# A change to a kernel

A Trainium2 kernel in raw Bass. Each change is traced through the code before it is run; then its result is given, and at the end why.

## The inputs

The reference program's inputs, by name, type and shape:

~~~text
x: float32 [32, 64, 128]
ctx_1024: float32 [32, 64, 128]
mask_Bx1xS2_ik1: int32 [32, 1, 64]
L0_xattn_Wq: float32 [128, 128]
L0_xattn_bq: float32 [128]
L0_xattn_Wk: float32 [128, 128]
L0_xattn_bk: float32 [128]
L0_xattn_Wv: float32 [128, 128]
L0_xattn_bv: float32 [128]
L0_xattn_Wo: float32 [128, 128]
L0_xattn_bo: float32 [128]
L0_ffn_wg: float32 [128, 8]
L0_ffn_w1: float32 [8, 128, 512]
L0_ffn_b1: float32 [8, 512]
L0_ffn_w2: float32 [8, 512, 128]
L0_ffn_b2: float32 [8, 128]
L1_xattn_Wq: float32 [128, 128]
L1_xattn_bq: float32 [128]
L1_xattn_Wk: float32 [128, 128]
L1_xattn_bk: float32 [128]
L1_xattn_Wv: float32 [128, 128]
L1_xattn_bv: float32 [128]
L1_xattn_Wo: float32 [128, 128]
L1_xattn_bo: float32 [128]
L1_xattn_g0: float32 [128]
L1_xattn_beta0: float32 [128]
L1_ffn_W: float32 [32, 128, 128]
L1_ffn_b: float32 [32, 128]
L1_ffn_ids: int32 [8]
L1_ffn_weights: float32 [8]
~~~

## The kernel

This version passes the check below. Parts that the changes do not touch are left out, as marked.

~~~python
from contextlib import ExitStack
import numpy as np
import concourse.bass as bass
from concourse import mybir
F32 = mybir.dt.float32
BF16 = mybir.dt.bfloat16
I32 = mybir.dt.int32
ALU = mybir.AluOpType
ACT = mybir.ActivationFunctionType
AX = mybir.AxisListType.X
P = 128
SEQS, LEN, D = 32, 64, 128
TOKENS = SEQS * LEN
TILES = TOKENS // P
PER = 2
GROUPS = TILES // PER
GC = PER * P
NSEQ = PER * P // LEN
TOPK = int(np.log(LEN))
PAD = 68
EXPERTS, HID = 8, 512
HC = HID // P
# ... lines 23 to 28 stand in the diff
SCALE = float(1.0 / np.sqrt(np.float32(D)))
SENTINEL = -3e38
CHOSEN = 3e38
MASKED = -1e9
FOREIGN = -1e30
def dft_constants():
    t = np.arange(LEN)
    fwd = np.zeros((P, 2, 2, 32))
    c1 = np.zeros((2, 2, 32, 2, LEN))
    c2 = np.zeros((2, 2, 32, 2, LEN))
    for b in range(2):
        rows = slice(b * LEN, (b + 1) * LEN)
        for k in range(32):
# ... lines 42 to 48 left out
            if k:
                c2[0, b, k, b] = -w * sin
                c2[1, b, k, b] = w * sin
    fwd = fwd.reshape(P, P)
    turned = np.roll(fwd, -64, axis=1)
    return fwd, turned, c1.reshape(P, P), c2.reshape(P, P)
# ... lines 55 to 70 stand in the diff
    es = ExitStack()
    with es:
        def sb(name, shape, dt=F32):
            return es.enter_context(nc.sbuf_tensor(name, shape, dt))
        def pb(name):
# ... lines 76 to 82 stand in the diff
        fwd = cst[:, 128:256]
        turned = cst[:, 256:384]
# ... lines 85 to 103 stand in the diff
        wg_s = sb("wg_s", [P, EXPERTS])
        biasf = sb("biasf", [P, 4 * D])
        bhi = sb("bhi", [P, 4 * D], BF16)
        bmid = sb("bmid", [P, 4 * D], BF16)
        bres = sb("bres", [P, 4 * D])
        bias3 = sb("bias3", [P, 4 * D], BF16)
# ... lines 110 to 123 left out
        ctx_g = sb("ctx_g", [P, PER, D])
# ... lines 125 to 139 left out
        xh2_g = sb("xh2_g", [P, PER, D])
# ... lines 141 to 148 left out
        run_s = sb("run_s", [P, EXPERTS * 2 * TILES])
        where = sb("where", [P, EXPERTS, 2, TILES])
        prod = sb("prod", [P, EXPERTS, 2, TILES])
        pos = sb("pos", [P, 2, TILES])
# ... lines 153 to 162 stand in the diff
        cols35 = sb("cols35", [P, 35])
        b2_b = sb("b2_b", [P, EXPERTS, D])
        w1_g = sb("w1_g", [P, HID])
# ... lines 166 to 171 stand in the diff
        wv1 = sb("wv1", [P, D])
        wo1 = sb("wo1", [P, D])
        ctxT_g = sb("ctxT_g", [P, GC])
        vT_g = sb("vT_g", [P, GC])
        kT_all = sb("kT_all", [P, TILES, P])
        vw_all = sb("vw_all", [P, TILES, D])
        bo1_b = sb("bo1_b", [P, D])
        g0_b = sb("g0_b", [P, D])
        beta0_b = sb("beta0_b", [P, D])
        mask_i = sb("mask_i", [P, TILES, LEN], I32)
        live = sb("live", [P, TILES, P])
        penalty = sb("penalty", [P, TILES, P])
        ids_b = sb("ids_b", [P, PICKS], I32)
        w_b = sb("w_b", [P, PICKS])
        ids_c = sb("ids_c", [PICKS, 1], I32)
        w_c = sb("w_c", [PICKS, 1])
        w_rep = sb("w_rep", [P, P])
        b_sel = sb("b_sel", [P, D])
        a_idx = sb("a_idx", [P, PICKS], I32)
        a_rows = sb("a_rows", [P, PICKS, D])
        a_sum = sb("a_sum", [P, D])
        a_mat = sb("a_mat", [P, D])
# ... lines 194 to 206 left out
        ve3 = sb("ve3", [P, 3 * PER])
        rstd3 = sb("rstd3", [P, 3, PER])
        nmr3 = sb("nmr3", [P, 3, PER])
# ... lines 210 to 216 stand in the diff
        s_x_in1 = sem("s_x_in1")
        s_ctx_in0 = sem("s_ctx_in0")
        s_ctx_in1 = sem("s_ctx_in1")
        s_w0_in = sem("s_w0_in")
        s_wg_in = sem("s_wg_in")
        s_b0_in = sem("s_b0_in")
        s_w1_in = sem("s_w1_in")
        s_w2_in = sem("s_w2_in")
        s_rows_in = sem("s_rows_in")
        s_b2_in = sem("s_b2_in")
        s_l1w_in = sem("s_l1w_in")
        s_vec_in = sem("s_vec_in")
# ... lines 229 to 237 stand in the diff
        s_nmr1 = sem("s_nmr1")
        s_xh = sem("s_xh")
        s_dft = sem("s_dft")
        s_dft_ev = sem("s_dft_ev")
        s_proj = sem("s_proj")
        s_q_ev = sem("s_q_ev")
        s_qk = sem("s_qk")
        s_corr = sem("s_corr")
        s_corr_ev = sem("s_corr_ev")
# ... lines 247 to 254 left out
        s_agg = sem("s_agg")
        s_outp = sem("s_outp")
        s_x1 = sem("s_x1")
# ... lines 258 to 264 stand in the diff
        s_logit_ev = sem("s_logit_ev")
# ... lines 266 to 273 stand in the diff
        s_kp = sem("s_kp")
        s_kp_ev = sem("s_kp_ev")
        s_vw = sem("s_vw")
        s_vw_ev = sem("s_vw_ev")
        s_cT = sem("s_cT")
        s_cT_ev = sem("s_cT_ev")
        s_aidx = sem("s_aidx")
        s_ag = sem("s_ag")
        s_abg = sem("s_abg")
        s_asum = sem("s_asum")
        s_aT = sem("s_aT")
        s_aT_ev = sem("s_aT_ev")
        s_wrep = sem("s_wrep")
        s_xr_in = sem("s_xr_in")
        s_xrT = sem("s_xrT")
        s_xrT_ev = sem("s_xrT_ev")
        s_w1c = sem("s_w1c")
        s_f1 = sem("s_f1")
# ... lines 292 to 294 left out
        s_y_out = sem("s_y_out")
# ... lines 296 to 324 left out
        def tiles(t, g):
            return t[:, bass.ds(PER * g, PER), :]
# ... lines 327 to 329 left out
        LAST = GROUPS - 1
        def sweep(eng, step, lag, last=GROUPS):
            for j in range(lag + 1):
                step(j, j)
            with eng.Fori(lag + 1, last) as j:
                step(j, lag + 1)
            for j in range(last, GROUPS + lag):
                step(j, j)
        def on(k, lag):
            return lag <= k <= LAST + lag
# ... lines 340 to 352 stand in the diff
                sp.dma_start(rows35[32 + i:33 + i, :], b.unsqueeze(0)).then_inc(s_rows_in, 16)
# ... lines 354 to 385 stand in the diff
            pool.memset(b_sel[:], 0.0).then_inc(s_pset, 1)
            pool.memset(biasf[:], 0.0).then_inc(s_pset, 1)
# ... lines 388 to 440 stand in the diff
                for k in range(2):
                    t = PER * j + tile
                    pool.indirect_dma_start(out=y_all[:, t, k, :], out_offset=None, in_=ybuf,
                                            in_offset=bass.IndirectOffsetOnAxis(
                                                ap=from_slot[:, k, t:t + 1], axis=0)
                                            ).then_inc(g_in[parity], 16)
            def step(j, k):
# ... lines 448 to 458 left out
                if on(k, 0):
                    pool.tensor_tensor(tiles(x_all, j), tiles(x1_all, j),
                                       beta0_b[:].unsqueeze(1).to_broadcast([P, PER, D]), ALU.add).then_inc(s_x2b, 1)
            for tile in range(PER):
                gather(0, 0, tile)
            for j in range(GROUPS + 3):
# ... lines 465 to 490 stand in the diff
                                          ACT.Identity, bias=nmr1[:, bass.ds(PER * j + t, 1)],
                                          scale=rstd1[:, bass.ds(PER * j + t, 1)])
                last.then_inc(s_xh, 1)
            act.wait_ge(s_nmr1, 1)
            normalise(0)
            def step(j, k):
                if on(k, 0):
                    act.wait_ge(s_dft, j + 1)
# ... lines 499 to 503 left out
                    act.activation(cf_g[:, :, 128:192], cf[:, :, 0:64], ACT.Copy).then_inc(s_dft_ev, 1)
# ... lines 505 to 508 left out
                if on(k, 2):
# ... lines 510 to 512 left out
                    act.activation(sT_g[:], bank[4][:, 0:GC], ACT.Copy).then_inc(s_sT_ev, 1)
                if on(k, 4):
# ... lines 515 to 517 left out
                    act.activation(xT2_g[:], bank[7][:, 0:GC], ACT.Copy).then_inc(s_xT2_ev, 1)
                if on(k, 1):
# ... lines 520 to 522 left out
                    act.activation(corr_g[:, :, 0:LEN], bank[3][:, 0:GC].rearrange("p (s l) -> p s l", s=NSEQ),
                                   ACT.Copy).then_inc(s_corr_ev, 1)
                    act.wait_ge(s_maxed, j)
                    act.activation(exp_g[:], diff_g[:], ACT.Exp).then_inc(s_exped, 1)
                if on(k, 0):
                    act.wait_ge(s_proj, j + 1)
                    if k > 0:
                        act.wait_ge(s_qk, j)
                    for t in range(PER):
                        act.activation(q_g[:, t, :], bank[1 + t][:, 3 * D:4 * D], ACT.Copy)
                        act.activation(v_all[:, bass.ds(PER * j + t, 1), :], bank[1 + t][:, 0:D], ACT.Copy
                                       ).then_inc(s_q_ev, 1)
                if on(k, 4):
                    act.wait_ge(s_logit, j - 3)
                    act.activation(tiles(lg_all, j - 4),
                                   bank[7][:, GC:GC + PER * EXPERTS].rearrange("p (t e) -> p t e", t=PER),
                                   ACT.Copy).then_inc(s_logit_ev, 1)
            sweep(act, step, 4, LAST)
            act.wait_ge(s_cT, 1)
            act.activation(cols35[:], bank[0][:, 0:35], ACT.Copy).then_inc(s_cT_ev, 1)
# ... lines 543 to 563 stand in the diff
                    act.wait_ge(s_f1, HC * e)
                act.activation(xrT_g[:], bank[5][:, :], ACT.Copy).then_inc(s_xrT_ev, 1)
            def gelu(e, first=False):
                for c in range(HC):
                    act.wait_ge(s_f1, HC * e + c + 1)
                    if not first:
                        act.wait_ge(s_f2, e)
                    act.activation(h_g[:, c, :], bank[1 + c][:, :], ACT.Gelu,
                                   bias=cols35[:, bass.ds(HC * e + c, 1)]).then_inc(s_gelu, 1)
            evict_rows(0, first=True)
            gelu(0, first=True)
            evict_rows(1)
            with act.Fori(1, EXPERTS - 1) as e:
# ... lines 577 to 582 stand in the diff
                                          ACT.Identity, bias=nmr3[:, n, t:t + 1], scale=rstd3[:, n, t:t + 1])
                return last
            def step(j, k):
                if on(k, 2):
# ... lines 587 to 589 left out
                    act.activation(pT_g[:], bank[1][:, 0:GC], ACT.Copy).then_inc(s_pT_ev, 1)
                if on(k, 1):
# ... lines 592 to 594 left out
                    act.activation(xT3_g[:], bank[0][:, 0:GC], ACT.Copy).then_inc(s_xT3_ev, 1)
                if on(k, 4):
# ... lines 597 to 599 left out
                    act.activation(xT4_g[:], bank[5][:, 0:GC], ACT.Copy).then_inc(s_xT4_ev, 1)
# ... lines 601 to 618 left out
                if on(k, 1):
                    act.wait_ge(s_scr_max, j)
                    if k > 1:
                        act.wait_ge(s_o, j - 1)
                    for t in range(PER):
# ... lines 624 to 637 stand in the diff
                    pe.wait_ge(s_ctx_copied, j + 1)
                    if k > 0:
                        pe.wait_ge(s_dft_ev, j)
                    for t in range(PER):
                        pe.matmul(bank[0][:, t * P:(t + 1) * P], xh_g[:, t, :], fwd, start=True, stop=True)
                        last = pe.matmul(bank[0][:, GC + t * P:GC + (t + 1) * P], ctx_g[:, t, :], fwd,
                                         start=True, stop=True)
                    last.then_inc(s_dft, 1)
# ... lines 646 to 661 left out
                if on(k, 4):
                    pe.wait_ge(s_xh2, j - 3)
# ... lines 664 to 668 left out
                if on(k, 1):
                    pe.wait_ge(s_qk, j)
                    if k > 1:
                        pe.wait_ge(s_corr_ev, j - 1)
# ... lines 673 to 676 left out
                if on(k, 3):
                    pe.wait_ge(s_agg, j - 2)
                    for t in range(PER):
                        o = bank[6][:, GC + t * D:GC + (t + 1) * D]
                        pe.matmul(o, agg_g[:, 2 * t:2 * t + 2, :].rearrange("p s l -> p (s l)"), wo0[:],
                                  start=True, stop=False)
                        last = pe.matmul(o, at_all[:], bias3[:, 3 * D:4 * D], start=False, stop=True)
# ... lines 684 to 689 stand in the diff
                        pe.wait_ge(s_q_ev, PER * j)
                    for t in range(PER):
                        b = bank[1 + t]
                        pe.matmul(b[:, 0:2 * D], cf_g[:, t, 0:128], wv0k0[:], start=True, stop=False)
                        pe.matmul(b[:, 0:2 * D], at_dc[:], bias3[:, 0:2 * D], start=False, stop=True)
# ... lines 695 to 706 left out
                if on(k, 2):
# ... lines 708 to 711 left out
                    for h, basis in enumerate((fwd, turned)):
                        last = pe.matmul(spec[:, :, h, :], basis, sT_g[:].rearrange("p (t d) -> p t d", t=PER),
                                         start=True, stop=True)
                    last.then_inc(s_spec, 1)
            sweep(pe, step, 4)
# ... lines 717 to 758 stand in the diff
                    last = pe.transpose(bank[5][:, c * P:(c + 1) * P], xr_g[:, c, :], ident)
                last.then_inc(s_xrT, 1)
            def expert(e, turn=True, first=False):
                pe.wait_ge(s_xrT_ev, e + 1)
                pe.wait_ge(s_w1c, e + 1)
                for c in range(HC):
                    if not first:
                        pe.wait_ge(s_gelu, HC * (e - 1) + c + 1)
                    pe.matmul(bank[1 + c][:, :], w1_g[:, c * P:(c + 1) * P], xrT_g[:], start=True, stop=True
                              ).then_inc(s_f1, 1)
# ... lines 769 to 772 left out
                for c in range(HC):
                    pe.wait_ge(s_gelu, HC * e + c + 1)
# ... lines 775 to 779 left out
            pe.wait_ge(s_vw_ev, GROUPS)
            pe.wait_ge(s_w2_in, 16)
            turn_rows(0, first=True)
            expert(0, first=True)
# ... lines 784 to 789 stand in the diff
                    if k > 2:
                        pe.wait_ge(s_pT_ev, j - 2)
                    for t in range(PER):
                        last = pe.transpose(bank[1][:, t * P:(t + 1) * P], p_g[:, t, :], ident)
# ... lines 794 to 817 left out
                if on(k, 1):
# ... lines 819 to 821 left out
                    pe.matmul(bank[2][:, 0:GC], wq1[:], xT3_g[:], start=True, stop=True).then_inc(s_qp, 1)
# ... lines 823 to 831 left out
                if on(k, 1):
# ... lines 833 to 835 left out
                    for t in range(PER):
                        last = pe.matmul(bank[7][:, t * P:(t + 1) * P], qT_g[:, t * P:(t + 1) * P],
                                         kT_all[:, bass.ds(PER * (j - 1) + t, 1), :].rearrange("p a d -> p (a d)"),
                                         start=True, stop=True)
                    last.then_inc(s_scr, 1)
            pe.wait_ge(s_aT_ev, 1)
# ... lines 842 to 847 stand in the diff
            v.memset(mv3[:], 0.0)
            v.memset(rstd3[:], 0.0)
            v.drain()
            for r in (0, 32, 64):
# ... lines 852 to 878 stand in the diff
                v.drain()
                for t in range(cols.start, cols.stop):
# ... lines 881 to 896 stand in the diff
                    last.then_inc(s_xh2, 1)
                if on(k, 3):
# ... lines 899 to 902 left out
                    v.tensor_tensor(agg_g[:], bank[6][:, 0:GC].rearrange("p (s l) -> p s l", s=NSEQ),
                                    rs.to_broadcast([P, NSEQ, LEN]), ALU.mult).then_inc(s_agg, 1)
                if on(k, 1):
                    v.wait_ge(s_corr_ev, j)
# ... lines 907 to 910 left out
                    first = top[:, :, 0:1]
                    v.tensor_tensor(diff_g[:, :, 0:LEN], corr_g[:, :, 0:LEN], first.to_broadcast([P, NSEQ, LEN]),
                                    ALU.subtract)
                    v.tensor_tensor(diff_g[:, :, LEN:LEN + TOPK], top[:, :, 0:TOPK],
                                    first.to_broadcast([P, NSEQ, TOPK]), ALU.subtract).then_inc(s_maxed, 1)
                if on(k, 3):
                    v.wait_ge(s_outp, j - 2)
                    v.tensor_tensor(tiles(x1_all, j - 3), bank[6][:, GC:2 * GC].rearrange("p (t d) -> p t d", t=PER),
                                    tiles(x_all, j - 3), ALU.add).then_inc(s_x1, 1)
# ... lines 920 to 942 left out
                if on(k, 3):
                    v.tensor_scalar(ve2[:], mv2[:, :, 1], EPS, None, ALU.add).then_inc(s_var2, 1)
                if on(k, 1):
                    v.reciprocal(rs_all[:, bass.ds(j - 1, 1), :], ssum[:])
                if on(k, 0):
                    v.wait_ge(s_proj, j + 1)
                    v.wait_ge(s_q_ev, PER * (j + 1))
# ... lines 950 to 954 left out
                    last.then_inc(s_qk, 1)
# ... lines 956 to 965 left out
            v.wait_ge(s_logit_ev, GROUPS)
            v.tensor_reduce(col[:, 0, :], lg_all[:], AX, ALU.max)
            v.drain()
            v.tensor_tensor(sc_a[:], lg_all[:], whole(col[:, 0, :]), ALU.subtract).then_inc(s_lg_exp, 1)
# ... lines 970 to 1019 left out
            v.tensor_scalar(keep[:], pos[:], float(CAP), None, ALU.is_lt)
            v.drain()
            v.tensor_tensor(gate[:], gate[:], keep[:], ALU.mult)
            v.tensor_tensor(tmp2[:], pos[:], keep[:], ALU.mult)
# ... lines 1024 to 1041 stand in the diff
                v.drain()
                last = v.scalar_tensor_tensor(out=a_sum[:], in0=a_rows[:, i, :], scalar=w_b[:, i:i + 1], in1=a_sum[:],
                                              op0=ALU.mult, op1=ALU.add)
            last.then_inc(s_asum, 1)
            v.wait_ge(s_mask_in, 32)
            for b in range(2):
                rows, mine, other = slice(b * LEN, (b + 1) * LEN), slice(b * LEN, (b + 1) * LEN),                     slice((1 - b) * LEN, (2 - b) * LEN)
# ... lines 1049 to 1052 left out
            for b in range(2):
                rows, mine = slice(b * LEN, (b + 1) * LEN), slice(b * LEN, (b + 1) * LEN)
# ... lines 1055 to 1057 left out
            def expert_out(e, first=False):
                v.wait_ge(s_f2, e + 1)
                if not first:
# ... lines 1061 to 1069 stand in the diff
            def step(j, k):
                if on(k, 3):
                    for t in range(PER):
                        v.scalar_tensor_tensor(out=t_g[:, t, :], in0=o_g[:, t, :], scalar=mv3[:, 1, t, 0:1],
                                               in1=g0_b[:], op0=ALU.subtract, op1=ALU.mult)
# ... lines 1075 to 1120 left out
                if on(k, 4):
# ... lines 1122 to 1124 left out
                    v.tensor_tensor(fin_g[:], bank[3][:, 0:GC].rearrange("p (t d) -> p t d", t=PER),
                                    tiles(x_all, j - 4), ALU.add).then_inc(s_fin, 1)
# ... lines 1127 to 1132 left out
                if k < GROUPS + 3:
                    v.wait_ge(s_rstd3_ok, j + 1)
                    v.scalar_tensor_tensor(out=nmr3[:], in0=mv3[:, :, :, 0], scalar=-1.0, in1=rstd3[:],
                                           op0=ALU.mult, op1=ALU.mult).then_inc(s_nmr3, 1)
                if on(k, 1):
# ... lines 1138 to 1140 left out
                    v.tensor_scalar(nmax[:], nmax[:], -1.0, None, ALU.mult).then_inc(s_scr_max, 1)
# ... lines 1142 to 1162 left out
~~~

## The check

Each version is built for the chip and then run in the instruction-level simulator with its race detector on. The run must end, and the outputs must be finite and agree with the reference within bounds. A version can fail by a data race, a semaphore race, a deadlock, NaN or inf, wrong values, a read of memory that it has not written, or a refusal by the build. The simulator fills memory that was never written with NaN and refuses most reads of bytes that still belong to an earlier tile.

## Change 1, to the kernel above

~~~diff
--- before.py
+++ after.py
@@ -23,6 +23,8 @@
 CAP = -(-2 * TOKENS // EXPERTS)
 SLOTS = EXPERTS * CAP
 SC = CAP // P
+CHUNKS = EXPERTS * SC
+MARKS = 8
 ADAPTERS, PICKS = 32, 8
 EPS = 1e-5
 GATE_EPS = 1e-9
@@ -55,16 +57,17 @@
 def constants():
     fwd, turned, c1, c2 = dft_constants()
     before = np.triu(np.ones((P, P)), 1)
-    seq = np.arange(P) // LEN
-    foreign = np.where(seq[:, None] == seq[None, :], 0.0, FOREIGN)
+    count = np.broadcast_to(np.arange(P), (P, P))
     small = np.zeros((P, P))
     small[:, 0:8] = np.arange(8)[None, :] * CAP
     small[:, 8:16] = 8 - np.arange(8)[None, :]
     small[:, 16] = np.arange(P)
     small[:, 32:48] = -0.5
+    small[:, 17] = 1 + np.arange(P)
+    small[:, 48:64] = np.arange(TILES)[None, :]
     seg = np.ones((P, EXPERTS, 2 * TILES))
     seg[:, :, 0] = 0.0
-    return np.concatenate([np.eye(P), fwd, turned, c1, c2, before, foreign, small, seg.reshape(P, -1)],
+    return np.concatenate([np.eye(P), fwd, turned, c1, c2, before, count, small, seg.reshape(P, -1)],
                           axis=1).astype(np.float32)
 def build(nc, x, ctx, mask, Wq0, bq0, Wk0, bk0, Wv0, bv0, Wo0, bo0, wg, w1, b1, w2, b2,
           Wq1, bq1, Wk1, bk1, Wv1, bv1, Wo1, bo1, g0, beta0, WA, bA, ids, weights, consts, out):
@@ -76,7 +79,7 @@
             return es.enter_context(nc.psum_tensor(name, [P, 512], F32))
         def sem(name):
             return es.enter_context(nc.semaphore(name))
-        xbuf = nc.dram_tensor("expert_rows_in", [SLOTS, D], F32, kind="Internal").ap()
+        xbuf = nc.dram_tensor("expert_rows_in", [1 + TOKENS, D], F32, kind="Internal").ap()
         ybuf = nc.dram_tensor("expert_rows_out", [SLOTS, D], F32, kind="Internal").ap()
         cst = sb("cst", [P, 8 * P + EXPERTS * 2 * TILES])
         ident = cst[:, 0:128]
@@ -85,19 +88,20 @@
         c1 = cst[:, 384:512]
         c2 = cst[:, 512:640]
         before = cst[:, 640:768]
-        foreign = cst[:, 768:896]
+        count = cst[:, 768:896]
         small = cst[:, 896:1024]
         slot0 = small[:, 0:8]
         prio = small[:, 8:16]
         lane = small[:, 16:17]
         neghalf = small[:, 32:48]
+        lane1 = small[:, 17:18]
+        tile_no = small[:, 48:64]
         segment = cst[:, 1024:1024 + 2 * TILES * EXPERTS]
         x_all = sb("x_all", [P, TILES, D])
         ctx_all = sb("ctx_all", [P, TILES, D])
         x1_all = sb("x1_all", [P, TILES, D])
         y_all = sb("y_all", [P, TILES, 2, D])
         v_all = y_all[:, :, 0, :]
-        xh2_all = y_all[:, :, 1, :]
         wv0k0 = sb("wv0k0", [P, 2 * D])
         wq0 = sb("wq0", [P, D])
         wo0 = sb("wo0", [P, D])
@@ -153,10 +157,16 @@
         base = sb("base", [P, 2, TILES])
         keep = sb("keep", [P, 2, TILES])
         tmp2 = sb("tmp2", [P, 2, TILES])
-        to_slot = sb("to_slot", [P, 2, TILES], I32)
         from_slot = sb("from_slot", [P, 2, TILES], I32)
         gate = sb("gate", [P, 2, TILES])
-        zeros = sb("zeros", [P, 1024])
+        chunk = sb("chunk", [P, 2, TILES])
+        place = sb("place", [P, 2, TILES])
+        count16 = sb("count16", [P, P], BF16)
+        hot_chunk = sb("hot_chunk", [P, 2 * TILES, CHUNKS], BF16)
+        hot_id = sb("hot_id", [P, 2 * TILES, 2, CHUNKS], BF16)
+        ids_f = sb("ids_f", [P, CHUNKS])
+        row_of = sb("row_of", [P, CHUNKS], I32)
+        zeros = sb("zeros", [1, D])
         w1_all = sb("w1_all", [P, EXPERTS, HID])
         w2_all = sb("w2_all", [P, EXPERTS, HC, D])
         rows35 = sb("rows35", [35, P])
@@ -166,6 +176,7 @@
         xr_g = sb("xr_g", [P, SC, D])
         xrT_g = sb("xrT_g", [P, CAP])
         h_g = sb("h_g", [P, HC, CAP])
+        hot_place = h_g[:].rearrange("p c s -> p (c s)").bitcast(BF16).rearrange("p (i q) -> p i q", q=P)
         y_g = sb("y_g", [P, SC, D])
         wq1 = sb("wq1", [P, D])
         wk1 = sb("wk1", [P, D])
@@ -210,7 +221,7 @@
         xh4_g = sb("xh4_g", [P, PER, D])
         xT4_g = sb("xT4_g", [P, GC])
         fin_g = sb("fin_g", [P, PER, D])
-        warm = sb("warm", [P, 1])
+        warm = sb("warm", [P, 2])
         bank = [pb(f"bank{i}") for i in range(8)]
         s_c_in = sem("s_c_in")
         s_x_in0 = sem("s_x_in0")
@@ -229,9 +240,14 @@
         s_mask_in = sem("s_mask_in")
         s_ad_in = sem("s_ad_in")
         s_zf_out = sem("s_zf_out")
+        s_warm = sem("s_warm")
+        s_xh2_out = sem("s_xh2_out")
+        s_split = sem("s_split")
+        s_marked = sem("s_marked")
+        s_table = sem("s_table")
+        s_row_of = sem("s_row_of")
         s_pset = sem("s_pset")
         s_bset = sem("s_bset")
-        s_zset = sem("s_zset")
         s_ctx_copied = sem("s_ctx_copied")
         s_var1 = sem("s_var1")
         s_rstd1 = sem("s_rstd1")
@@ -258,7 +274,6 @@
         s_var2 = sem("s_var2")
         s_rstd2_ok = sem("s_rstd2_ok")
         s_xh2 = sem("s_xh2")
-        s_xh2_kept = sem("s_xh2_kept")
         s_xT2 = sem("s_xT2")
         s_xT2_ev = sem("s_xT2_ev")
         s_logit = sem("s_logit")
@@ -266,8 +281,6 @@
         s_lg_exp = sem("s_lg_exp")
         s_onehot = sem("s_onehot")
         s_counted = sem("s_counted")
-        s_slots = sem("s_slots")
-        s_scat = sem("s_scat")
         s_ctx2 = sem("s_ctx2")
         s_ctxT = sem("s_ctxT")
         s_ctxT_ev = sem("s_ctxT_ev")
@@ -340,13 +353,17 @@
         @block.sync
         def _(sp):
             xv, cv = tokens_of(x), tokens_of(ctx)
+            sp.dma_start(x_all[:, 0:4], xv[:, 0:4]).then_inc(s_x_in0, 16)
             sp.dma_start(cst[:], consts).then_inc(s_c_in, 16)
-            sp.dma_start(x_all[:, 0:4], xv[:, 0:4]).then_inc(s_x_in0, 16)
             sp.dma_start(ctx_all[:, 0:4], cv[:, 0:4]).then_inc(s_ctx_in0, 16)
             for w, dst in ((Wv0, wv0k0[:, 0:D]), (Wk0, wv0k0[:, D:2 * D]), (Wq0, wq0[:]), (Wo0, wo0[:])):
                 sp.dma_start(dst, w).then_inc(s_w0_in, 16)
             sp.dma_start(x_all[:, 4:16], xv[:, 4:16]).then_inc(s_x_in1, 16)
             sp.dma_start(ctx_all[:, 4:16], cv[:, 4:16]).then_inc(s_ctx_in1, 16)
+            sp.dma_start(ids_b[:], ids.partition_broadcast(P)).then_inc(s_ad_in, 16)
+            sp.dma_start(w_b[:], weights.partition_broadcast(P)).then_inc(s_ad_in, 16)
+            sp.dma_start(ids_c[:], ids.unsqueeze(1)).then_inc(s_ad_in, 16)
+            sp.dma_start(w_c[:], weights.unsqueeze(1)).then_inc(s_ad_in, 16)
             sp.dma_start(wg_s[:], wg).then_inc(s_wg_in, 16)
             sp.dma_start(rows35[0:32, :], b1.rearrange("e (c h) -> (e c) h", c=HC)).then_inc(s_rows_in, 16)
             for i, b in enumerate((bq1, bk1, bv1)):
@@ -354,32 +371,33 @@
             for w, dst in ((Wq1, wq1), (Wk1, wk1), (Wv1, wv1), (Wo1, wo1)):
                 sp.dma_start(dst[:], w).then_inc(s_l1w_in, 16)
             sp.dma_start(w1_all[:], w1.rearrange("e d h -> d e h")).then_inc(s_w1_in, 16)
+            sp.wait_ge(s_pset, 7)
+            sp.dma_start(xbuf[0:1, :], zeros[:]).then_inc(s_zf_out, 16)
             sp.dma_start(w2_all[:], w2.rearrange("e (c h) d -> h e c d", c=HC)).then_inc(s_w2_in, 16)
             sp.dma_start(b2_b[:].rearrange("p e d -> p (e d)"),
                          b2.rearrange("e d -> (e d)").partition_broadcast(P)).then_inc(s_b2_in, 16)
-            sp.wait_ge(s_scat, 16 * 2 * TILES)
-            def load_rows(e, first=False):
-                if not first:
-                    sp.wait_ge(s_xrT, e)
-                sp.dma_start(xr_g[:], xbuf[bass.ds(e * CAP, CAP), :].rearrange("(p c) d -> p c d", c=SC)
-                             ).then_inc(s_xr_in, 16)
-            def store_rows(e):
+            for v, dst in ((bo1, bo1_b), (g0, g0_b), (beta0, beta0_b)):
+                sp.dma_start(dst[:], v.partition_broadcast(P)).then_inc(s_vec_in, 16)
+            for b in range(2):
+                src = mask.rearrange("(t b) a l -> b (a t) l", b=2)[b]
+                sp.dma_start(mask_i[b * LEN:(b + 1) * LEN, :, :],
+                             src.partition_broadcast(LEN)).then_inc(s_mask_in, 16)
+            rows = xbuf[1:1 + TOKENS, :].rearrange("(t p) d -> p t d", p=P)
+            with sp.Fori(0, GROUPS) as j:
+                sp.wait_ge(s_xh2, j + 1)
+                sp.dma_start(tiles(rows, j), xh2_g[:]).then_inc(s_xh2_out, 16)
+            with sp.Fori(0, EXPERTS) as e:
                 sp.wait_ge(s_y, e + 1)
-                sp.dma_start(ybuf[bass.ds(e * CAP, CAP), :].rearrange("(p c) d -> p c d", c=SC), y_g[:]
+                sp.dma_start(ybuf[bass.ds(e * CAP, CAP), :].rearrange("(c p) d -> p c d", c=SC), y_g[:]
                              ).then_inc(s_y_out, 16)
-            load_rows(0, first=True)
-            load_rows(1)
-            with sp.Fori(2, EXPERTS) as e:
-                load_rows(e)
-                store_rows(e - 2)
-            store_rows(EXPERTS - 2)
-            store_rows(EXPERTS - 1)
             ov = tokens_of(out)
             with sp.Fori(0, GROUPS) as g:
                 sp.wait_ge(s_fin, g + 1)
                 sp.dma_start(tiles(ov, g), fin_g[:]).then_inc(s_out_done, 16)
             sp.wait_ge(s_out_done, 16 * GROUPS)
-            sp.wait_ge(s_zf_out, 64)
+            sp.wait_ge(s_zf_out, 16)
+            sp.wait_ge(s_xh2_out, 16 * GROUPS)
+            sp.wait_ge(s_y_out, 16 * EXPERTS)
         @block.gpsimd
         def _(pool):
             pool.memset(bias3[:], 0.0).then_inc(s_pset, 1)
@@ -388,53 +406,55 @@
             pool.memset(top[:], SENTINEL).then_inc(s_pset, 1)
             pool.memset(corr_g[:], SENTINEL).then_inc(s_pset, 1)
             pool.memset(ones16[:], 1.0).then_inc(s_pset, 1)
-            pool.memset(zeros[:], 0.0).then_inc(s_zset, 1)
+            pool.memset(zeros[:], 0.0).then_inc(s_pset, 1)
             pool.wait_ge(s_c_in, 16)
             def copy_ctx(j):
                 if isinstance(j, int) and j in (0, 2):
                     pool.wait_ge(s_ctx_in0 if j == 0 else s_ctx_in1, 16)
                 pool.tensor_copy(ctx_g[:], tiles(ctx_all, j)).then_inc(s_ctx_copied, 1)
-            copy_ctx(0)
-            for part in range(2):
+            def deviation(part):
                 cols = slice(4 * part, 4 + 12 * part)
                 pool.wait_ge(s_var1, part + 1)
                 pool.tensor_tensor(rstd1[:, cols], ve1[:, cols], neghalf[:, cols], ALU.pow).then_inc(s_rstd1, 1)
+            deviation(0)
+            copy_ctx(0)
+            deviation(1)
             def step(j, k):
-                if on(k, 4):
-                    pool.wait_ge(s_xh2, j - 3)
-                    pool.tensor_copy(tiles(xh2_all, j - 4), xh2_g[:]).then_inc(s_xh2_kept, 1)
                 if k < LAST:
                     pool.wait_ge(s_dft, j + 1)
                     copy_ctx(j + 1)
                 if on(k, 3):
                     pool.wait_ge(s_var2, j - 2)
                     pool.tensor_tensor(rstd2[:], ve2[:], neghalf[:, 0:PER], ALU.pow).then_inc(s_rstd2_ok, 1)
-            sweep(pool, step, 4, LAST)
-            pool.wait_ge(s_ad_in, 64)
-            pool.wait_ge(s_aidx, 1)
-            for i in range(PICKS):
-                pool.indirect_dma_start(out=a_rows[:, i, :], out_offset=None, in_=WA.rearrange("a o d -> (a o) d"),
-                                        in_offset=bass.IndirectOffsetOnAxis(ap=a_idx[:, i:i + 1], axis=0)
-                                        ).then_inc(s_ag, 16)
-            pool.indirect_dma_start(out=b_sel[0:PICKS, :], out_offset=None, in_=bA,
-                                    in_offset=bass.IndirectOffsetOnAxis(ap=ids_c[:], axis=0)).then_inc(s_abg, 16)
-            pool.wait_ge(s_slots, 1)
-            pool.wait_ge(s_zf_out, 64)
-            pool.wait_ge(s_xh2_kept, GROUPS)
-            for k in range(2):
-                for t in range(TILES):
-                    pool.indirect_dma_start(out=xbuf, in_=xh2_all[:, t, :], in_offset=None,
-                                            out_offset=bass.IndirectOffsetOnAxis(ap=to_slot[:, k, t:t + 1], axis=0),
-                                            bounds_check=SLOTS - 1, oob_is_err=False).then_inc(s_scat, 16)
-            pool.wait_ge(s_w1_in, 16)
-            def first_layer(e, first=False):
-                if not first:
-                    pool.wait_ge(s_f1, HC * e)
-                pool.tensor_copy(w1_g[:], w1_all[:, bass.ds(e, 1), :].rearrange("p a h -> p (a h)")
-                                 ).then_inc(s_w1c, 1)
-            first_layer(0, first=True)
-            with pool.Fori(1, EXPERTS) as e:
-                first_layer(e)
+                if isinstance(k, int) and k < 3:
+                    if k == 0:
+                        pool.wait_ge(s_ad_in, 64)
+                        pool.wait_ge(s_aidx, 1)
+                        pool.indirect_dma_start(out=b_sel[0:PICKS, :], out_offset=None, in_=bA,
+                                                in_offset=bass.IndirectOffsetOnAxis(ap=ids_c[:], axis=0)
+                                                ).then_inc(s_abg, 16)
+                    for i in range(3 * k, min(3 * k + 3, PICKS)):
+                        pool.indirect_dma_start(out=a_rows[:, i, :], out_offset=None,
+                                                in_=WA.rearrange("a o d -> (a o) d"),
+                                                in_offset=bass.IndirectOffsetOnAxis(ap=a_idx[:, i:i + 1], axis=0)
+                                                ).then_inc(s_ag, 16)
+            sweep(pool, step, 3, LAST)
+            pool.wait_ge(s_dft, GROUPS)
+            pool.tensor_copy(ctx_g[:], tiles(ctx_all, 0)).then_inc(s_ctx2, 1)
+            with pool.Fori(1, GROUPS) as j:
+                pool.wait_ge(s_ctxT, j)
+                pool.tensor_copy(ctx_g[:], tiles(ctx_all, j)).then_inc(s_ctx2, 1)
+            pool.wait_ge(s_row_of, 1)
+            pool.wait_ge(s_zf_out, 16)
+            pool.wait_ge(s_xh2_out, 16 * GROUPS)
+            for e in range(EXPERTS):
+                if e > 0:
+                    pool.wait_ge(s_xrT, e)
+                for c in range(SC):
+                    pool.indirect_dma_start(out=xr_g[:, c, :], out_offset=None, in_=xbuf,
+                                            in_offset=bass.IndirectOffsetOnAxis(
+                                                ap=row_of[:, e * SC + c:e * SC + c + 1], axis=0)
+                                            ).then_inc(s_xr_in, 16)
             pool.wait_ge(s_vec_in, 48)
             pool.wait_ge(s_y_out, 16 * EXPERTS)
             def gather(j, parity, tile):
@@ -465,26 +485,12 @@
                 step(j, j)
         @block.scalar
         def _(act):
+            act.wait_ge(s_pset, 3)
             for i, b in enumerate((bv0, bk0, bq0, bo0)):
-                if i == 0:
-                    act.wait_ge(s_pset, 3)
                 act.dma_start(biasf[0:65:32, i * D:(i + 1) * D], b.partition_broadcast(3)).then_inc(s_b0_in, 16)
-            for v, dst in ((bo1, bo1_b), (g0, g0_b), (beta0, beta0_b)):
-                act.dma_start(dst[:], v.partition_broadcast(P)).then_inc(s_vec_in, 16)
-            act.dma_start(ids_b[:], ids.partition_broadcast(P)).then_inc(s_ad_in, 16)
-            act.dma_start(w_b[:], weights.partition_broadcast(P)).then_inc(s_ad_in, 16)
-            act.dma_start(ids_c[:], ids.unsqueeze(1)).then_inc(s_ad_in, 16)
-            act.dma_start(w_c[:], weights.unsqueeze(1)).then_inc(s_ad_in, 16)
-            for b in range(2):
-                src = mask.rearrange("(t b) a l -> b (a t) l", b=2)[b]
-                act.dma_start(mask_i[b * LEN:(b + 1) * LEN, :, :],
-                              src.partition_broadcast(LEN)).then_inc(s_mask_in, 16)
-            act.wait_ge(s_zset, 1)
-            for i in range(4):
-                act.dma_start(xbuf[i * 1024:(i + 1) * 1024, :].rearrange("(p r) d -> p (r d)", p=P), zeros[:]
-                              ).then_inc(s_zf_out, 16)
-            act.activation(warm[:], zeros[:, 0:1], ACT.Exp)
-            act.wait_ge(s_pset, 6)
+            act.wait_ge(s_warm, 1)
+            act.activation(warm[:, 0:1], warm[:, 1:2], ACT.Exp)
+            act.wait_ge(s_pset, 7)
             def normalise(j):
                 for t in range(PER):
                     last = act.activation(xh_g[:, t, :], x_all[:, bass.ds(PER * j + t, 1), :].rearrange("p a d -> p (a d)"),
@@ -543,21 +549,23 @@
             act.wait_ge(s_lg_exp, 1)
             act.activation(sc_b[:], sc_a[:], ACT.Exp).then_inc(s_lg_exp, 1)
             act.wait_ge(s_cT_ev, 1)
-            def keys_values(j):
-                act.wait_ge(s_ctxT, j + 1)
-                act.activation(ctxT_g[:], bank[1][:, 0:GC], ACT.Copy).then_inc(s_ctxT_ev, 1)
-                act.wait_ge(s_kp, j + 1)
-                act.activation(tiles(kT_all, j), bank[2][:, 0:GC].rearrange("p (t k) -> p t k", t=PER), ACT.Identity,
-                               bias=cols35[:, 33:34])
-                act.activation(vT_g[:], bank[2][:, GC:2 * GC], ACT.Identity,
-                               bias=cols35[:, 34:35]).then_inc(s_kp_ev, 1)
-                act.wait_ge(s_vw, j + 1)
-                act.activation(tiles(vw_all, j), bank[3][:, 0:GC].rearrange("p (t d) -> p t d", t=PER), ACT.Copy
-                               ).then_inc(s_vw_ev, 1)
-            with act.Fori(0, GROUPS) as j:
-                keys_values(j)
-            act.wait_ge(s_aT, 1)
-            act.activation(a_mat[:], bank[0][:, 128:256], ACT.Copy).then_inc(s_aT_ev, 1)
+            def keys_values(j, k):
+                if on(k, 0):
+                    act.wait_ge(s_ctxT, j + 1)
+                    if k > 0:
+                        act.wait_ge(s_kp, j)
+                    act.activation(ctxT_g[:], bank[1][:, 0:GC], ACT.Copy).then_inc(s_ctxT_ev, 1)
+                if on(k, 2):
+                    act.wait_ge(s_vw, j - 1)
+                    act.activation(tiles(vw_all, j - 2), bank[3][:, 0:GC].rearrange("p (t d) -> p t d", t=PER),
+                                   ACT.Copy).then_inc(s_vw_ev, 1)
+                if on(k, 1):
+                    act.wait_ge(s_kp, j)
+                    act.activation(tiles(kT_all, j - 1), bank[2][:, 0:GC].rearrange("p (t k) -> p t k", t=PER),
+                                   ACT.Identity, bias=cols35[:, 33:34])
+                    act.activation(vT_g[:], bank[2][:, GC:2 * GC], ACT.Identity,
+                                   bias=cols35[:, 34:35]).then_inc(s_kp_ev, 1)
+            sweep(act, keys_values, 2)
             def evict_rows(e, first=False):
                 act.wait_ge(s_xrT, e + 1)
                 if not first:
@@ -577,6 +585,8 @@
                 gelu(e)
                 evict_rows(e + 1)
             gelu(EXPERTS - 1)
+            act.wait_ge(s_aT, 1)
+            act.activation(a_mat[:], bank[0][:, 128:256], ACT.Copy).then_inc(s_aT_ev, 1)
             def normalise(dst, src, g, n):
                 for t in range(PER):
                     last = act.activation(dst[:, t, :], src[:, bass.ds(PER * g + t, 1), :].rearrange("p a d -> p (a d)"),
@@ -624,14 +634,13 @@
                         last = act.activation(p_g[:, t, :], sc_g[:, t, :], ACT.Exp, bias=nmax[:, t:t + 1],
                                               accum_out=psums[:, t:t + 1])
                     last.then_inc(s_p_ok, 1)
-            act.activation(warm[:], zeros[:, 0:1], ACT.Exp)
+            act.activation(warm[:, 0:1], warm[:, 1:2], ACT.Exp)
             sweep(act, step, 4)
         @block.tensor
         def _(pe):
             pe.wait_ge(s_c_in, 16)
             pe.wait_ge(s_w0_in, 64)
-            pe.wait_ge(s_bset, 1)
-            pe.wait_ge(s_pset, 6)
+            pe.wait_ge(s_pset, 7)
             def step(j, k):
                 if on(k, 0):
                     pe.wait_ge(s_xh, j + 1)
@@ -684,6 +693,8 @@
                     last.then_inc(s_outp, 1)
                 if on(k, 0):
                     pe.wait_ge(s_dft_ev, j + 1)
+                    if k == 0:
+                        pe.wait_ge(s_bset, 1)
                     if k > 0:
                         pe.wait_ge(s_qk, j)
                     if k > 0:
@@ -717,42 +728,49 @@
             pe.wait_ge(s_rows_in, 64)
             pe.wait_ge(s_dft_ev, GROUPS)
             pe.transpose(bank[0][:, 0:35], rows35[:], ident[0:35, 0:35]).then_inc(s_cT, 1)
+            pe.wait_ge(s_l1w_in, 64)
+            pe.wait_ge(s_q_ev, PER * GROUPS)
+            pe.wait_ge(s_qk, GROUPS)
+            pe.wait_ge(s_corr_ev, GROUPS)
+            def keys_values(j, k):
+                if on(k, 0):
+                    pe.wait_ge(s_ctx2, j + 1)
+                    if k > 0:
+                        pe.wait_ge(s_ctxT_ev, j)
+                    for t in range(PER):
+                        last = pe.transpose(bank[1][:, t * P:(t + 1) * P], ctx_g[:, t, :], ident)
+                    last.then_inc(s_ctxT, 1)
+                if on(k, 2):
+                    pe.wait_ge(s_kp_ev, j - 1)
+                    if k > 2:
+                        pe.wait_ge(s_vw_ev, j - 2)
+                    for t in range(PER):
+                        last = pe.matmul(bank[3][:, t * D:(t + 1) * D], vT_g[:, t * P:(t + 1) * P], wo1[:],
+                                         start=True, stop=True)
+                    last.then_inc(s_vw, 1)
+                if on(k, 1):
+                    pe.wait_ge(s_ctxT_ev, j)
+                    if k > 1:
+                        pe.wait_ge(s_kp_ev, j - 1)
+                    pe.matmul(bank[2][:, 0:GC], wk1[:], ctxT_g[:], start=True, stop=True)
+                    pe.matmul(bank[2][:, GC:2 * GC], wv1[:], ctxT_g[:], start=True, stop=True).then_inc(s_kp, 1)
+            for j in range(4):
+                keys_values(j, j)
             pe.wait_ge(s_onehot, 1)
             pe.matmul(bank[7][:, 0:256], before16[:], hot16[:].rearrange("p e k t -> p (e k t)"), start=True, stop=True)
             pe.matmul(bank[7][:, 256:512], ones16[:], hot16[:].rearrange("p e k t -> p (e k t)"),
                       start=True, stop=True).then_inc(s_counted, 1)
-            pe.wait_ge(s_l1w_in, 64)
-            pe.wait_ge(s_q_ev, PER * GROUPS)
-            pe.wait_ge(s_qk, GROUPS)
-            pe.wait_ge(s_corr_ev, GROUPS)
-            def keys_values(j, first=False):
-                pe.wait_ge(s_ctx2, j + 1)
-                if not first:
-                    pe.wait_ge(s_ctxT_ev, j)
-                for t in range(PER):
-                    last = pe.transpose(bank[1][:, t * P:(t + 1) * P], ctx_g[:, t, :], ident)
-                last.then_inc(s_ctxT, 1)
-                pe.wait_ge(s_ctxT_ev, j + 1)
-                if not first:
-                    pe.wait_ge(s_kp_ev, j)
-                pe.matmul(bank[2][:, 0:GC], wk1[:], ctxT_g[:], start=True, stop=True)
-                pe.matmul(bank[2][:, GC:2 * GC], wv1[:], ctxT_g[:], start=True, stop=True).then_inc(s_kp, 1)
-                pe.wait_ge(s_kp_ev, j + 1)
-                if not first:
-                    pe.wait_ge(s_vw_ev, j)
-                for t in range(PER):
-                    last = pe.matmul(bank[3][:, t * D:(t + 1) * D], vT_g[:, t * P:(t + 1) * P], wo1[:],
-                                     start=True, stop=True)
-                last.then_inc(s_vw, 1)
-            keys_values(0, True)
-            with pe.Fori(1, GROUPS) as j:
-                keys_values(j)
-            pe.wait_ge(s_asum, 1)
-            pe.wait_ge(s_wrep, 1)
-            pe.wait_ge(s_abg, 16)
-            pe.transpose(bank[0][:, 128:256], a_sum[:], ident).then_inc(s_aT, 1)
+            for j in range(4, GROUPS + 2):
+                keys_values(j, j)
+            for i in range(2 * TILES):
+                if i % MARKS == 0:
+                    pe.wait_ge(s_marked, i // MARKS + 1)
+                last = pe.matmul(bank[6][:, 0:2 * CHUNKS], hot_place[:, i, :],
+                                 hot_id[:, i, :, :].rearrange("p h c -> p (h c)"),
+                                 start=(i == 0), stop=(i == 2 * TILES - 1))
+            last.then_inc(s_table, 1)
             def turn_rows(e, first=False):
-                pe.wait_ge(s_xr_in, 16 * (e + 1))
+                pe.wait_ge(s_xr_in, 16 * SC * (e + 1))
                 if not first:
                     pe.wait_ge(s_xrT_ev, e)
                 for c in range(SC):
@@ -784,6 +802,10 @@
             with pe.Fori(1, EXPERTS - 1) as e:
                 expert(e)
             expert(EXPERTS - 1, turn=False)
+            pe.wait_ge(s_asum, 1)
+            pe.wait_ge(s_wrep, 1)
+            pe.wait_ge(s_abg, 16)
+            pe.transpose(bank[0][:, 128:256], a_sum[:], ident).then_inc(s_aT, 1)
             def step(j, k):
                 if on(k, 2):
                     pe.wait_ge(s_p_ok, j - 1)
@@ -842,6 +864,7 @@
             sweep(pe, step, 4)
         @block.vector
         def _(v):
+            v.memset(warm[:], 0.0).then_inc(s_warm, 1)
             v.memset(at_dc[:], 0.0)
             v.memset(at_all[:], 0.0)
             v.memset(w_rep[:], 0.0)
@@ -852,27 +875,9 @@
                 v.memset(at_all[r:r + 1, :], 1.0)
                 v.memset(at_dc[r:r + 1, 0:1], float(LEN))
                 v.memset(at_dc[r:r + 1, 32:33], float(LEN))
-            v.wait_ge(s_pset, 6)
-            v.wait_ge(s_b0_in, 64)
-            v.tensor_copy(bhi[:], biasf[:])
-            v.drain()
-            v.tensor_tensor(bres[:], biasf[:], bhi[:], ALU.subtract)
-            v.drain()
-            v.tensor_copy(bmid[:], bres[:])
-            v.drain()
-            v.tensor_tensor(bres[:], bres[:], bmid[:], ALU.subtract)
-            v.tensor_copy(bias3[0:1, :], bhi[0:1, :])
-            v.tensor_copy(bias3[32:33, :], bmid[32:33, :])
-            v.drain()
-            v.tensor_copy(bias3[64:65, :], bres[64:65, :]).then_inc(s_bset, 1)
-            v.wait_ge(s_c_in, 16)
-            v.wait_ge(s_ad_in, 64)
-            v.tensor_scalar(a_idx[:], ids_b[:], float(D), lane, ALU.mult, ALU.add).then_inc(s_aidx, 1)
-            v.tensor_scalar(w_rep[0:PICKS, :], ident[0:PICKS, :], 0.0, w_c[:], ALU.mult, ALU.add).then_inc(s_wrep, 1)
-            v.wait_ge(s_x_in0, 16)
-            for part in range(2):
-                if part:
-                    v.wait_ge(s_x_in1, 16)
+            def statistics(part):
+                v.wait_ge(s_x_in1 if part else s_x_in0, 16)
+                v.nop(nofuse=True)
                 cols = slice(4 * part, 4 + 12 * part)
                 for t in range(cols.start, cols.stop):
                     v.bn_stats(st1[:, t, :], x_all[:, t, :])
@@ -881,16 +886,40 @@
                     v.bn_aggr(mv1[:, t, :], st1[:, t, :])
                 v.drain()
                 v.tensor_scalar(ve1[:, cols], mv1[:, cols, 1], EPS, None, ALU.add).then_inc(s_var1, 1)
+            def mean_over_deviation(part):
+                cols = slice(4 * part, 4 + 12 * part)
                 v.wait_ge(s_rstd1, part + 1)
                 v.scalar_tensor_tensor(out=nmr1[:, cols], in0=mv1[:, cols, 0], scalar=-1.0, in1=rstd1[:, cols],
                                        op0=ALU.mult, op1=ALU.mult).then_inc(s_nmr1, 1)
+            statistics(0)
+            v.wait_ge(s_pset, 6)
+            v.wait_ge(s_b0_in, 64)
+            v.tensor_copy(bhi[:], biasf[:])
+            mean_over_deviation(0)
+            v.drain()
+            v.tensor_tensor(bres[:], biasf[:], bhi[:], ALU.subtract)
+            v.drain()
+            v.tensor_copy(bmid[:], bres[:])
+            v.drain()
+            v.tensor_tensor(bres[:], bres[:], bmid[:], ALU.subtract)
+            v.tensor_copy(bias3[0:1, :], bhi[0:1, :])
+            v.tensor_copy(bias3[32:33, :], bmid[32:33, :])
+            v.drain()
+            v.tensor_copy(bias3[64:65, :], bres[64:65, :]).then_inc(s_bset, 1)
+            statistics(1)
+            v.wait_ge(s_c_in, 16)
+            v.wait_ge(s_ad_in, 64)
+            v.tensor_scalar(a_idx[:], ids_b[:], float(D), lane, ALU.mult, ALU.add).then_inc(s_aidx, 1)
+            v.tensor_scalar(w_rep[0:PICKS, :], ident[0:PICKS, :], 0.0, w_c[:], ALU.mult, ALU.add).then_inc(s_wrep, 1)
+            mean_over_deviation(1)
+            v.tensor_copy(count16[:], count)
             v.tensor_copy(before16[:], before)
             def step(j, k):
                 if on(k, 4):
                     v.wait_ge(s_rstd2_ok, j - 3)
                     if k > 4:
                         v.wait_ge(s_xT2, j - 4)
-                        v.wait_ge(s_xh2_kept, j - 4)
+                        v.wait_ge(s_xh2_out, 16 * (j - 4))
                     for t in range(PER):
                         last = v.tensor_scalar(xh2_g[:, t, :], x1_all[:, bass.ds(PER * (j - 4) + t, 1), :],
                                                mv2[:, t, 0:1], rstd2[:, t:t + 1], ALU.subtract, ALU.mult)
@@ -1024,18 +1053,42 @@
             v.drain()
             v.tensor_tensor(from_slot[:], tmp2[:], base[:], ALU.add)
             v.drain()
-            v.tensor_scalar(tmp2[:], keep[:], -float(SLOTS), float(SLOTS), ALU.mult, ALU.add)
-            v.drain()
-            v.tensor_tensor(tmp2[:], tmp2[:], base[:], ALU.add)
-            v.drain()
-            v.tensor_tensor(to_slot[:], tmp2[:], pos[:], ALU.add).then_inc(s_slots, 1)
-            def copy_ctx(j, first=False):
+            v.tensor_scalar(chunk[:], pos[:], float(P), None, ALU.is_ge)
+            for c in range(2, SC):
+                v.drain()
+                v.scalar_tensor_tensor(out=chunk[:], in0=pos[:], scalar=float(c * P), in1=chunk[:],
+                                       op0=ALU.is_ge, op1=ALU.add)
+            v.drain()
+            v.scalar_tensor_tensor(out=place[:], in0=chunk[:], scalar=-float(P), in1=pos[:],
+                                   op0=ALU.mult, op1=ALU.add)
+            v.scalar_tensor_tensor(out=tmp2[:], in0=base[:], scalar=1.0 / P, in1=chunk[:],
+                                   op0=ALU.mult, op1=ALU.add)
+            v.drain()
+            v.tensor_tensor(hot_chunk[:], tmp2[:].rearrange("p k t -> p (k t)").unsqueeze(2).to_broadcast(
+                [P, 2 * TILES, CHUNKS]), count[:, 0:CHUNKS].unsqueeze(1).to_broadcast([P, 2 * TILES, CHUNKS]),
+                ALU.is_equal)
+            v.drain()
+            for k in range(2):
+                pairs = slice(k * TILES, (k + 1) * TILES)
+                v.tensor_tensor(hot_id[:, pairs, 0, :], hot_chunk[:, pairs, :],
+                                tile_no.unsqueeze(2).to_broadcast([P, TILES, CHUNKS]), ALU.mult)
+            v.tensor_scalar(hot_id[:, :, 1, :], hot_chunk[:], lane1, None, ALU.mult)
+            for i in range(2 * TILES):
+                last = v.tensor_scalar(hot_place[:, i, :], count16[:], place[:, i // TILES, i % TILES:i % TILES + 1],
+                                       None, ALU.is_equal)
+                if i % MARKS == MARKS - 1:
+                    last.then_inc(s_marked, 1)
+            v.wait_ge(s_table, 1)
+            v.tensor_copy(ids_f[:], bank[6][:, 0:CHUNKS])
+            v.drain()
+            v.scalar_tensor_tensor(out=row_of[:], in0=ids_f[:], scalar=float(P),
+                                   in1=bank[6][:, CHUNKS:2 * CHUNKS], op0=ALU.mult, op1=ALU.add).then_inc(s_row_of, 1)
+            def first_layer(e, first=False):
                 if not first:
-                    v.wait_ge(s_ctxT, j)
-                v.tensor_copy(ctx_g[:], tiles(ctx_all, j)).then_inc(s_ctx2, 1)
-            copy_ctx(0, first=True)
-            with v.Fori(1, GROUPS) as j:
-                copy_ctx(j)
+                    v.wait_ge(s_f1, HC * e)
+                v.tensor_copy(w1_g[:], w1_all[:, bass.ds(e, 1), :].rearrange("p a h -> p (a h)")).then_inc(s_w1c, 1)
+            v.wait_ge(s_w1_in, 16)
+            first_layer(0, first=True)
             v.wait_ge(s_ag, 16 * PICKS)
             v.tensor_scalar(a_sum[:], a_rows[:, 0, :], w_b[:, 0:1], None, ALU.mult)
             for i in range(1, PICKS):
@@ -1061,9 +1114,12 @@
                     v.wait_ge(s_y_out, 16 * e)
                 v.tensor_tensor(y_g[:], bank[6][:, :].rearrange("p (s d) -> p s d", s=SC),
                                 b2_b[:, bass.ds(e, 1), :].to_broadcast([P, SC, D]), ALU.add).then_inc(s_y, 1)
+            first_layer(1)
             expert_out(0, first=True)
-            with v.Fori(1, EXPERTS) as e:
+            with v.Fori(1, EXPERTS - 1) as e:
+                first_layer(e + 1)
                 expert_out(e)
+            expert_out(EXPERTS - 1)
             v.wait_ge(s_vec_in, 48)
             def row(t3, t):
                 return t3[:, bass.ds(t, 1), :].rearrange("p a d -> p (a d)")
~~~

### Trace

1. Diff in order.
- Constants: `foreign` becomes `count`; `small` gains columns 17 and 48:64.
- `xbuf` becomes [2049, 128].
- Buffers: `to_slot` and `xh2_all` go; `chunk`, `place`, `count16`, `hot_chunk`, `hot_id`, `ids_f`, `row_of` arrive; `hot_place` is a view of `h_g`; `zeros` shrinks, `warm` grows.
- Semaphores: `s_warm`, `s_xh2_out`, `s_split`, `s_marked`, `s_table`, `s_row_of` in; `s_zset`, `s_xh2_kept`, `s_slots`, `s_scat` out.
- SP: takes loads from ACT, stores `xh2_g`, no longer loads expert rows.
- Pool: lag 3, adapter gathers early, `ctx_g` copies, row gathers.
- ACT and PE: pipelined `keys_values`, table matmuls into bank 6, later `s_aT`.
- DVE: reordered statistics, one-hot table, `first_layer`.

2. Start-up. Pool's `s_pset` memsets are bias3, b_sel, biasf, top, corr_g, ones16 and zeros: 7. ACT's wait for 3 covers biasf if the order is as numbered (lines 386-387 show b_sel then biasf). `zeros` is number 7, and SP waits for 7 before reading it. `warm` is written by DVE and ACT waits `s_warm` 1.

3. Can the statistics reorder hang? DVE: statistics(0) needs only `s_x_in0` and gives `s_var1` 1. Pool deviation(0) gives `s_rstd1` 1; DVE gives `s_nmr1` 1 after `s_b0_in` 64, which ACT issues after pset 3. DVE then does bias3 and statistics(1) (`s_var1` 2), then `s_aidx`, then waits `s_rstd1` 2. Pool does copy_ctx(0), deviation(1), and only in step 0 waits `s_aidx`, which precedes DVE's wait anyway. No cycle.

4. PE no longer waits `s_bset` at the top. DFT reads xh_g, ctx_g and fwd only. The first printed read of at_dc and bias3 is the projection at k=0, behind `pe.wait_ge(s_bset, 1)`. The row 0 and 32 copies are followed by a drain before the incrementing one.

5. Pool sweep, lag 3, LAST=7: trips 0-3, Fori 4-6, then 7-10. `on(k,3)` covers groups 0-7; copy_ctx(j+1) runs for j 0-6. Adapter picks are 0-2, 3-5, 6-7: 8 gathers, `s_ag` 128, what DVE awaits. The b_sel memset is before its gather through DVE's pset wait and `s_aidx`. rstd2 overwrite: DVE reads group j-4 at the start of its step and increments `s_var2` for j-3 later, so Pool writes after the read.

6. xh2_g reuse. SP waits `s_xh2` j+1 and stores with +16. DVE at j=5 waits `16*(5-4)`=16, group 0 landed, before writing group 1; at j=11 waits 112 before group 7. Only one store is in flight, so partial counts of two DMAs cannot mix, the hazard the Trainium skill's DMA page describes for a shared semaphore.

7. ctx_g second pass: Pool waits `s_dft` 8, copies group 0, then for j=1..7 waits `s_ctxT` j, so the PE's read is over.

8. `keys_values`. Trip 0: PE ctxT=1; ACT ctxT_ev=1. Trip 1: PE ctxT=2, kp=1; ACT awaits kp 1, ctxT_ev=2, kp_ev=1. Trip 2: PE ctxT=3, awaits kp_ev 1, vw=1, kp=2; ACT awaits kp 2, ctxT_ev=3, then vw 1, vw_ev=1, kp_ev=2. Trip 8: kp=8 after kp_ev 7; vw=7. Trip 9: kp_ev 8, vw_ev 7, vw=8. ACT sweeps 0-2, Fori 3-7, then 8, 9: the same ten trips.
Is vT_g overwritten early? ACT writes group j-1 after `s_vw` j-1, which read group j-2. ctxT_g is protected by `s_kp` j. Banks 1, 2 and 3 are each rewritten behind the preceding eviction count. The table and count matmuls sit after trip 3 behind `s_onehot`; DVE reaches that without later ACT work visible, because ACT's Exp on `s_lg_exp` precedes its sweep.

9. Table arithmetic. CAP=512, SC=4, CHUNKS=32. chunk = [pos≥128]+[pos≥256]+[pos≥384]; place = pos-128·chunk. A dropped pos≥512 gives chunk 3, place≥128, matching no count 0..127. Assuming base is e·512 (its lines are unseen, but from_slot uses it so), base/128+chunk is 4e+chunk. hot_id holds tile 0..15 and lane 1..128, exact in bf16. The result 128·tile+lane1 is token+1, range 1..2048; an empty slot gives 0, the zero row. xbuf has 2049 rows: in bounds.

10. hot_place: h_g holds 4·512 fp32, 4096 bf16 per partition, 32×128. PE waits `s_marked` 1..4 at i=0, 8, 16, 24; DVE increments at i=7, 15, 23, 31, and hot_id is earlier on that in-order queue. Could gelu(0) overwrite hot_place early? ACT waits `s_f1` 1, incremented by a matmul behind the table matmuls, and the Trainium skill's TensorE page says matmuls complete in program order.

11. Bank 6: start only at i=0, stop at 31, 64 columns, no other group between. DVE's earlier bank 6 reads precede its marks. row_of takes one PSUM input (in1) with ids_f in SBUF, legal. PE's next writes to bank 6 follow `s_xr_in`, hence `s_row_of`.

12. Row layout: xr_g[q, c] is slot 512e+128c+q, and ybuf is stored with "(c p)", which matches; from_slot is e·512+pos. `s_xr_in` gains 64 per expert; PE waits 64(e+1), and Pool starts expert e only after `s_xrT` e. Pool also holds `s_xh2_out` 128 and `s_zf_out` 16 before reading xbuf.

13. first_layer on DVE: w1c=1; first_layer(1) waits f1 4, then expert_out(0). Loop e=1..6: first_layer(e+1) waits f1 4(e+1), given by expert e's first layer, which needs w1c e+1 and gelus, not y(e). expert_out(7) ends. No cycle.

14. aT moved: PE transposes into bank 0 after the experts; ACT evicts after gelu(7), and PE waits `s_aT_ev` before its sweep. cols35 was read from bank 0 before ACT's keys_values, which PE has followed through `s_vw_ev` 8.

15. Space: +6912 B of tables +4 for warm, −128 to_slot, −3584 zeros: about 3.2 KB net. The total cannot be formed from visible lines. Whether hidden lines still use `foreign` is not visible.

16. No fault found. The riskiest new access is hot_place inside h_g, closed by `act.wait_ge(s_f1, HC * e + c + 1)`; the next is xh2_g's store, closed by `v.wait_ge(s_xh2_out, 16 * (j - 4))`. The forecast is a pass, with residual doubt about the space total and unseen lines.

Verdict before the run: it passes the check (chance of passing: 82 in 100).

### Result

The version passed the check.

## Why change 1 passed

A near version failed with a data race:

~~~text
PsumBankConflict: PSUM bank conflict (core 0): Activation READ(bank1) and the earlier PE WRITE(bank1) both use PSUM bank 1, partitions 0-31, and nothing orders them: the earlier instruction is PE instruction #275 and engine Activation is only synchronized with PE instructions through #273.
Prior Instruction I-1425 :  PE Matmult out=[dt.float32@bank1_set+128:[[512, 128], [1, 128]]] in=[dt.float32@cst_set:[[1280, 128], [1, 128]], dt.float32@ctx_g_set+128:[[256, 128], [1, 128]]] start_tensor_calc=True stop_tensor_calc=True is_transpose=True tile_size=(128, 128) tile_position=(0, 0)  update:S[s_ctx_free]++1
[cut]
~~~

From that version to this one (the hunks that bear on the fault; 5 others are left out):

~~~diff
--- before.py
+++ after.py
@@ -281,5 +283,4 @@
         s_counted = sem("s_counted")
         s_ctx2 = sem("s_ctx2")
-        s_ctx_free = sem("s_ctx_free")
         s_ctxT = sem("s_ctxT")
         s_ctxT_ev = sem("s_ctxT_ev")
@@ -439,6 +440,8 @@
                                                 ).then_inc(s_ag, 16)
             sweep(pool, step, 3, LAST)
-            with pool.Fori(0, GROUPS) as j:
-                pool.wait_ge(s_ctx_free, j + 1)
+            pool.wait_ge(s_dft, GROUPS)
+            pool.tensor_copy(ctx_g[:], tiles(ctx_all, 0)).then_inc(s_ctx2, 1)
+            with pool.Fori(1, GROUPS) as j:
+                pool.wait_ge(s_ctxT, j)
                 pool.tensor_copy(ctx_g[:], tiles(ctx_all, j)).then_inc(s_ctx2, 1)
             pool.wait_ge(s_row_of, 1)
@@ -730,5 +733,4 @@
             pe.wait_ge(s_qk, GROUPS)
             pe.wait_ge(s_corr_ev, GROUPS)
-            pe.nop(nofuse=True).then_inc(s_ctx_free, 1)
             def keys_values(j, k):
                 if on(k, 0):
@@ -738,6 +740,5 @@
                     for t in range(PER):
                         last = pe.transpose(bank[1][:, t * P:(t + 1) * P], ctx_g[:, t, :], ident)
-                    last.then_inc(s_ctx_free, 1)
-                    pe.nop(nofuse=True).then_inc(s_ctxT, 1)
+                    last.then_inc(s_ctxT, 1)
                 if on(k, 2):
                     pe.wait_ge(s_kp_ev, j - 1)
~~~

In trip 0 ACT evicts bank 1 in `act.activation(ctxT_g[:], bank[1][:, 0:GC], ACT.Copy)` after only `act.wait_ge(s_ctxT, j + 1)`; later trips also pass `act.wait_ge(s_kp, j)`. That wait is safe because the second transpose itself carries the count: `last.then_inc(s_ctxT, 1)`.

The near version put `s_ctx_free` on that transpose and `s_ctxT` on a following `pe.nop(nofuse=True)`. The PSUM page of the Trainium skill states the deciding rule: a nop is a sequencer instruction, held only until prior work is dispatched, so its increment can fire while the transpose still writes. An increment on the producing instruction fires at completion.

The message fits. PE instruction #275 writes `bank1_set+128`, the t=1 transpose, and updates `s_ctx_free`; ACT reads bank 1 but is synchronized with PE only through #273. The message does not name the waiting semaphore, but the printed ACT code waits on `s_ctxT`.

With `s_ctx_free` gone, Pool reuses `ctx_g` behind `pool.wait_ge(s_dft, GROUPS)` for the first copy and `pool.wait_ge(s_ctxT, j)` afterwards. Both counts come from PE instructions that read `ctx_g`. The race detector passes this form; a chip was not run.

The trace in hindsight. The forecast was right. Steps 7 and 8 came nearest to the deciding place: step 7 states that the PE's read of `ctx_g` is over, and step 8 counts `s_ctxT` trip by trip. Neither says why ACT may read bank 1: the increment rides on the transpose itself.

One statement in step 8 is false: "The table and count matmuls sit after trip 3 behind `s_onehot`". Only the two count matmuls do; the table matmuls follow all ten trips, 0 to 9, behind `s_marked` 1 to 4.

Step 9 rested on unseen lines for `base`. The pass settles the doubts about the space total and any leftover use of `foreign`.

To carry over: when a change adds or moves a semaphore that lets another engine read a PSUM bank, check that the increment sits on the matmul or transpose that writes the bank, on a later matmul or transpose, or on a drain, not on a nop behind it with no wait or drain between.
